# A change to a kernel

A Trainium2 kernel in Tile. Each change is traced through the code before it is run; then its result is given, and at the end why.

## The inputs

From the reference program:

~~~python
kernel_name = 'mk_seq_postln_d2_jaxref_r4_7ae0bc'
~~~

The reference program's inputs, by name, type and shape:

~~~text
L0_attn_x: float32 [2, 1024, 512]
L0_attn_cos: float32 [1024, 32]
L0_attn_sin: float32 [1024, 32]
L0_attn_Wq: float32 [512, 512]
L0_attn_Wk: float32 [512, 512]
L0_attn_Wv: float32 [512, 512]
L0_attn_Wo: float32 [512, 512]
L0_ffn_gate_up_packed: int32 [2816, 64]
L0_ffn_gate_up_scales: float16 [4, 2816]
L0_ffn_down_packed: int32 [512, 176]
L0_ffn_down_scales: float16 [11, 512]
L1_attn_Wq: float32 [32, 512]
L1_attn_Wk: float32 [32, 512]
L1_attn_Wog: float32 [512, 512]
L1_attn_Wig: float32 [512, 512]
L1_attn_Wo: float32 [512, 512]
L1_attn_g_norm_w: float32 [512]
L1_ffn_router_weight: float32 [512]
L1_ffn_router_bias: float32 [1]
L1_ffn_w1: float32 [512, 2048]
L1_ffn_b1: float32 [2048]
L1_ffn_w2: float32 [2048, 512]
L1_ffn_b2: float32 [512]
~~~

## The kernel

This version passes the check below. Parts that the changes do not touch are left out, as marked.

~~~python
import contextlib
from contextlib import ExitStack
import numpy as np
import concourse.bass as bass
import concourse.tile as tile
from concourse import mybir
from concourse._compat import with_exitstack
F32 = mybir.dt.float32
F32R = mybir.dt.float32r
F16 = mybir.dt.float16
BF16 = mybir.dt.bfloat16
I32 = mybir.dt.int32
# ... lines 13 to 15 left out
PSUM = bass.MemoryType.PSUM
DRAM = bass.MemoryType.DRAM
P = 128
B, T, C = 2, 1024, 512
NB = 4
KC = C // P
I_FF = 1408
NI = I_FF // P
DFF = 2048
NF = DFF // P
TOPK = 512
ROW = C + 4
CH = 64
# ... lines 29 to 34 stand in the diff
    same = (tt // CH) == (ii // CH)
    mid = (ii // CH) * CH + CH // 2 - 1
    e1 = np.where(same & (tt > mid) & (tt <= ii), 1.0, 0.0)
# ... lines 38 to 40 left out
    parts = {
        "ident": np.eye(P),
# ... lines 43 to 51 left out
    at, n = {}, 0
    for name, a in parts.items():
        at[name] = (n, a.shape[1])
# ... lines 55 to 58 left out
_TABLE, _AT, _SHIFT = _constants()
@with_exitstack
def body(ctx: ExitStack, tc: tile.TileContext, a: dict, out: bass.AP):
    nc = tc.nc
    cpool = ctx.enter_context(tc.tile_pool(name="const", bufs=1))
    xpool = ctx.enter_context(tc.tile_pool(name="x", bufs=1))
    xtp = ctx.enter_context(tc.tile_pool(name="xT", bufs=1))
    wpool = ctx.enter_context(tc.tile_pool(name="w", bufs=1))
    sp = ctx.enter_context(tc.tile_pool(name="small", bufs=3))
    psum = ctx.enter_context(tc.tile_pool(name="psum", bufs=1, space=PSUM))
    dram = ctx.enter_context(tc.tile_pool(name="dram", bufs=1, space=DRAM))
    rings, turn_of = {"mm": range(4), "acc": range(4, 8)}, {"mm": 0, "acc": 0, "sum": 0, "free": 0}
    def bank(ring, name):
        i = rings[ring][turn_of[ring] % len(rings[ring])]
        turn_of[ring] += 1
        return psum.tile([P, 512], F32, tag=f"bank{i}", name=name)
    def mm_bank(name):
        return bank("mm", name)
    def acc_bank(name):
        return bank("acc", name)
# ... lines 79 to 85 stand in the diff
    def const(name):
        at, n = _AT[name]
        return table[:, at : at + n]
    ident = const("ident")
    def place_w(i, name):
        return wpool.tile([P, KC, C], F32, tag=f"A{i}", name=name)
    Wq, Wk, Wv, Wo = (place_w(i, name) for i, name in enumerate(("Wq", "Wk", "Wv", "Wo")))
    x_row = [xpool.tile([P, 4, ROW], F32, tag=f"x{i}", name=f"x{i}") for i in range(NB)]
    x_t = [x[:, :, :C] for x in x_row]
    def load_w(dst, name):
        nc.sync.dma_start(out=dst, in_=a[name].rearrange("(k p) o -> p k o", p=P))
    def xT_slot(i, name, dtype=F32):
        return xtp.tile([P, KC, 512], dtype, tag=f"xT{i}", name=name)
# ... lines 99 to 110 left out
    for k in range(KC):
        for half in ((slice(0, 256), slice(256, 512)) if k == 0 else (slice(0, 512),)):
            nc.sync.dma_start(out=Wk[:, k, half], in_=a["WkT"][k * P : (k + 1) * P, half])
        for part in ((slice(0, 128), slice(128, 256), slice(256, 512)) if k == 0 else (slice(0, 512),)):
            (nc.sync if part.start == 256 else nc.scalar).dma_start(out=t[:, k, part], in_=src[:, k, part])
    xT = {0: t}
    load_x(0)
    xT[1] = load_xT(1)
    shift = cpool.tile([P, 1], I32, name="shift")
# ... lines 120 to 126 stand in the diff
        nc.gpsimd.tensor_copy(
            x_row[blk][:, :, C:], const("place")[:, 4 * blk : 4 * blk + 4].unsqueeze(2).to_broadcast([P, 4, ROW - C])
        )
    gw = cpool.tile([P, KC], F32, name="gw")
    b1 = cpool.tile([P, NF], F32, name="b1")
    rw = cpool.tile([P, C], F32, name="rw")
    b2 = cpool.tile([P, C], F32, name="b2")
    rb = cpool.tile([P, 1], F32, name="rb")
    wqk = cpool.tile([P, KC, 64], F32, name="wqk")
    def load_rest():
# ... lines 137 to 142 stand in the diff
        nc.sync.dma_start(out=wqk[:, :, 0:32], in_=a["W1qT"].rearrange("(k p) o -> p k o", p=P))
        nc.sync.dma_start(out=wqk[:, :, 32:64], in_=a["W1kT"].rearrange("(k p) o -> p k o", p=P))
    def layernorm(x, mv, eps=1e-5, by=nc.vector):
        n = x.shape[1]
        rs = sp.tile([P, 4], F32, tag="rs", name="rs")
        nc.vector.tensor_scalar_add(rs[:, :n], mv[:, :, 1], eps)
        power = nc.gpsimd.tensor_tensor(rs[:, :n], rs[:, :n], const("mhalf")[:, :n], ALU.pow).ins
        for i in range(n):
            by.tensor_scalar(x[:, i], x[:, i], mv[:, i, 0:1], rs[:, i : i + 1], ALU.subtract, ALU.mult)
        return power
    def row_stats(mv, x):
        st = sp.tile([P, 6], F32, tag="st", name="st")
        nc.vector.bn_stats(st, x)
        nc.vector.bn_aggr(mv, st)
    last_turned = [None]
    def transposed(x, name, room=mm_bank):
        pt = room(name)
        for k in range(KC):
            ins = nc.tensor.transpose(pt[:, k * P : (k + 1) * P], x[:, k * P : (k + 1) * P], ident).ins
        last_turned[0] = ins
        return pt
    def split_tiles(blk):
        i, j = ((2, 2), (1, 0), (0, 1), (2, 2))[blk]
        hi = xT_slot(i, "x1Th", F32R)
        lo = wpool.tile([P, KC, 512], F32R, tag=f"A{j}", name="x1Tl")
        return hi, lo
    def split_quarter(parts, blk, i, room=mm_bank):
        hi, lo = (t[:, :, i * P : (i + 1) * P] for t in parts)
        pt = transposed(x_t[blk][:, i], "x1Tp", room).rearrange("p (k t) -> p k t", k=KC)
        nc.scalar.copy(hi, pt)
        nc.vector.tensor_sub(lo, pt, hi.bitcast(F32))
    def project(ps, lhs, w, start=True, stop=True):
        for k in range(KC):
            nc.tensor.matmul(ps, lhs[:, k], w[:, k], start=start and k == 0, stop=stop and k == KC - 1)
# ... lines 177 to 203 stand in the diff
    def unpack_some(n):
        for _ in range(n):
            job = next(to_unpack, None)
# ... lines 207 to 212 stand in the diff
            e = e.rearrange("p (r c) -> p r c", r=2)
        nc.scalar.activation(e, ps, AF.Relu, scale=-1.0)
        last_elu[0] = nc.scalar.activation(e, e, AF.Exp, scale=-1.0).ins
        anchor[0] = nc.vector.scalar_tensor_tensor(dst, ps, 0.0, e, ALU.max, ALU.add).ins
    ones = wk.tile([P, P], F32, name="ones", bufs=1)
    nc.vector.memset(ones, 1.0)
    idle = bank("acc", "idle")
    for _ in range(8):
        ins = nc.tensor.matmul(idle[:, :P], ones, ones, start=True, stop=True).ins
# ... lines 222 to 224 left out
    def new_pair(name):
        return wk.tile([P, 2, C], F32, tag="kq", name=name, bufs=3)
    pieces_of = lambda t: t.rearrange("p (k c) -> p k c", k=2)
    def sums_of_weights(w, rooms):
        B11, B12, B21, B22 = (w[:, 2 * e : 2 * e + 2, 256 * o : 256 * o + 256] for e in range(2) for o in range(2))
        T1, T2, T4, T3 = (*rooms, B12)[:4]
        for dst, x, y in ((T1, B12, B11), (T2, B22, T1), (T4, B21, T2), (T3, B22, B12)):
            nc.vector.tensor_sub(dst, x, y)
        return T1, T2, T3, T4
    def by_seven(x, w, T, rooms, pairs, ready):
        A11, A12, A21, A22 = (x[:, 2 * e : 2 * e + 2, 256 * t : 256 * t + 256] for t in range(2) for e in range(2))
        B11, B12, B21, B22 = (w[:, 2 * e : 2 * e + 2, 256 * o : 256 * o + 256] for e in range(2) for o in range(2))
        T1, T2, T3, T4 = T
        S1, S2, S3 = rooms
        def product(ps, a, b, first):
            with behind():
                for r in range(2):
                    for k in range(2):
                        ins = nc.tensor.matmul(
                            ps[:, 256 * r : 256 * r + 256], a[:, k, r * P : (r + 1) * P], b[:, k],
                            start=first and r == 0 and k == 0, stop=k == 1, skip_group_check=True,
                        ).ins
            last_pe[0] = ins
            return ps.rearrange("p (r c) -> p r c", r=2)
# ... lines 249 to 252 left out
        c11, c12, c21, c22 = (pairs[t][:, :, 256 * o : 256 * o + 256] for t in range(2) for o in range(2))
# ... lines 254 to 257 left out
        p2 = product(mm_bank("P2"), A12, B21, True)
# ... lines 259 to 264 left out
        p7 = product(side, S3, T3, True)
# ... lines 266 to 280 left out
    slices = lambda t, at, to: [pieces_of(t[:, i]) for i in range(at, to)]
    pairs_of, mv_of, G_of, acc_of, ksum_of = {}, {}, {}, {}, {}
    tile_of = lambda i: slice(i * P, (i + 1) * P)
# ... lines 284 to 307 left out
    def spread_ksum(b):
        sp_ = mm_bank("ksumb")
        with behind():
            last_pe[0] = nc.tensor.matmul(sp_, ones, ksum_of[b], start=True, stop=True).ins
        nc.scalar.copy(ksum_of[b].rearrange("p (j c d) -> p c j d", j=4, c=4), by_heads(sp_))
    by_heads = lambda x: x.rearrange("p (c j d) -> p c j d", c=4, j=4)
# ... lines 314 to 320 stand in the diff
            e = wk.tile([P, C], F32, tag="e", name="qk")
            nc.vector.tensor_mul(e, x, ksum_of[blk // 2])
            z = sp.tile([P, 16], F32, tag="z", name="z", bufs=2)
            nc.vector.tensor_reduce(z, e.rearrange("p (h d) -> p h d", d=32), AX.X, ALU.add)
            nc.vector.tensor_scalar_add(z, z, 1e-6)
            nc.vector.reciprocal(z, z)
            x3 = x.rearrange("p (h d) -> p h d", d=32)
            weighed[0] = nc.vector.tensor_mul(x3, x3, z.unsqueeze(2).to_broadcast([P, 16, 32])).ins
    weighed = [None]
    vkm_of, qT, TG, o_of, parts = {}, {}, {}, {}, []
    def values(b):
        vk = mm_bank("vk")
        with behind():
            for c in range(KC):
                cut = slice(c * P, (c + 1) * P)
# ... lines 336 to 339 left out
        nc.scalar.copy(vkm_of[b], vk.rearrange("p (c d) -> p c d", c=KC))
    def G_rows(b):
        gp = [acc_bank("gp") for _ in range(4)]
        quad = lambda i: slice(32 * i, 32 * i + 32)
        for j in range(4):
            for c in range(KC):
                with behind():
                    last_pe[0] = nc.tensor.matmul(
                        gp[j][quad(c)], vkm_of[b][quad(j), c, quad(j)], Wo[quad(j), c], start=True, stop=True
# ... lines 349 to 362 stand in the diff
        nc.scalar.copy(qT[blk][:, :, tile_of(i)], pt.rearrange("p (k t) -> p k t", k=KC))
    def o_products(blk):
        A11, A12, A21, A22 = (qT[blk][:, 2 * e : 2 * e + 2, 256 * t : 256 * t + 256] for t in range(2) for e in range(2))
        G = G_of[blk // 2]
        B11, _, B21, B22 = (G[:, 2 * e : 2 * e + 2, 256 * o : 256 * o + 256] for e in range(2) for o in range(2))
        (T1, T2, T3, T4), S1 = TG[blk // 2]
        S2 = pieces_of(wk.tile([P, 512], F32, tag="qS", name="qS", bufs=1))
        def product(ps, a, b, first, t, o):
            with behind():
                for r in range(2):
                    for k in range(2):
                        ins = nc.tensor.matmul(
                            ps[:, 256 * r : 256 * r + 256], a[:, k, r * P : (r + 1) * P], b[:, k],
                            start=first and r == 0 and k == 0, stop=k == 1, skip_group_check=True,
                        ).ins
            last_pe[0] = ins
            x = x_t[blk][:, 2 * t : 2 * t + 2, 256 * o : 256 * o + 256]
            nc.vector.tensor_add(x, x, ps.rearrange("p (r c) -> p r c", r=2))
# ... lines 381 to 400 left out
        mv = mv_of[blk] = sp.tile([P, 4, 2], F32, tag="mv", name="mv")
# ... lines 402 to 416 left out
            mv_of[blk] = sp.tile([P, 4, 2], F32, tag="mv", name="mv")
# ... lines 418 to 428 left out
    first = [mm_bank("kp") for _ in range(4)]
# ... lines 430 to 438 left out
    rings.update(mm=(0, 1), sum=(2, 3))
    turn_of.update(mm=0)
    Ts = {"k": sums_of_weights(Wk, slices(Tk, 0, 3))}
# ... lines 442 to 449 left out
        for _ in products:
# ... lines 451 to 467 left out
    job = lambda n: [lambda: unpack_some(n)]
# ... lines 469 to 472 left out
    step = lambda f, *x: [lambda: f(*x)]
    def all_free():
        rings["free"] = rings["mm"]
    for b in range(B):
        i, j = 2 * b, 2 * b + 1
        if b:
            run(
                k_products(i),
                turns(1, 0, 1) + job(1), job(1),
                turns(1, 2, 3) + some_o(1, 1) + job(1), some_o(1, 2) + job(1), some_o(1, 5) + job(1),
            )
        q_ready = [] if b else step(q_weights)
        run(
            k_products(j), [],
# ... lines 487 to 497 stand in the diff
            q_products(i, lambda t: weigh(i, t)), [],
            some_xk(j, 0, 1) + job(1 + b), some_xk(j, 2) + step(spread_ksum, b) + job(1), some_xk(j, 3) + job(1 + b),
        )
        if b == 0:
            xT[2] = load_xT(2)
        split = [step(split_some, n) if b else [] for n in range(4)]
        rings["free"] = (rings["sum"][(turn_of["sum"] + 1) % 2],)
# ... lines 505 to 513 left out
        if b == 0:
            xT[3] = load_xT(3)
# ... lines 516 to 519 left out
    late = mv_of[3]
    unpack_some(1000)
    sg = wk.tile([KC * FG, P], F32, name="sg", bufs=1)
    nc.gpsimd.tensor_copy(sg, gus)
# ... lines 524 to 532 stand in the diff
        if 0 in part:
            xT[blk] = xT_tile("x2T")
        for i in part:
            pt = transposed(x_t[blk][:, i], "x2Tp")
            nc.scalar.copy(xT[blk][:, :, i * P : (i + 1) * P], pt.rearrange("p (k t) -> p k t", k=KC))
        return last_turned[0]
    def logits(b, room):
        lT = mm_bank("lT")
        for k in range(KC):
            for g in range(2):
                with tc.issue_after(last_turned[0]):
                    last_turned[0] = nc.tensor.matmul(
                        lT[64 * g : 64 * g + 64], wqk[:, k], xT[2 * b + g][:, k], start=k == 0, stop=k == KC - 1
                    ).ins
        nc.scalar.copy(room, lT)
        return room
    def turned_logits(lT):
        lp = mm_bank("lp")
        for i in range(4):
            last_turned[0] = nc.tensor.transpose(lp[:, i * P : (i + 1) * P], lT[:, i * P : (i + 1) * P], ident).ins
        return lp
    class Gates:
        def __init__(self, lp, rooms):
# ... lines 556 to 569 left out
            nc.vector.tensor_reduce(den, q, AX.X, ALU.add)
            nc.vector.reciprocal(den, den)
            nc.vector.tensor_mul(q, q, den.unsqueeze(2).to_broadcast([P, 8, 32]))
        def decayed(self, kd, e):
            ep = mm_bank("ep")
            ins = nc.tensor.matmul(
                ep[:, :256], const("suf"), self.l.rearrange("p i d -> p (i d)"), start=True, stop=True
            ).ins
            nc.scalar.activation(e.rearrange("p i d -> p (i d)"), ep[:, :256], AF.Exp)
# ... lines 579 to 687 stand in the diff
                rs = roots[blk] = sp.tile([P, 4], F32, tag="rs", name="rs")
                nc.vector.tensor_scalar_add(rs, mv[:, :, 1], 1e-5)
                nc.gpsimd.tensor_tensor(rs, rs, const("mhalf"), ALU.pow)
# ... lines 691 to 789 stand in the diff
            n = int(np.prod(shape))
            x = big[:, at : at + n]
            if len(shape) == 1:
                return x
            return x.rearrange(f"p ({' '.join(names)}) -> p {' '.join(names)}", **dict(zip(names, shape)))
        def part(i, shape, name=None):
            return shaped(2048 * i, shape)
        gsums = [part(i, [2, KC, 256]) for i in range(3)]
        W1oT = part(3, [4, 512])
        kd_room, o_room = shaped(8192, [8, 32]), shaped(9216, [KC, 512])
# ... lines 800 to 807 left out
        def sums_of_gate():
            nc.vector.tensor_add(gS1, gA21, gA22)
            nc.vector.tensor_sub(gS2, gS1, gA11)
            nc.vector.tensor_sub(gS3, gA11, gA21)
            nc.vector.tensor_sub(gS4, gA12, gS2)
# ... lines 813 to 845 stand in the diff
    load_w(W1o, "W1oT")
    nc.sync.dma_start(out=w1, in_=a["w1"].rearrange("(k p) f -> p k f", p=P))
    jk = ctx.enter_context(tc.tile_pool(name="jk", bufs=2))
    s3 = ctx.enter_context(ExitStack())
    wk = s3.enter_context(tc.tile_pool(name="s3", bufs=1))
    NJ = NF // 2
# ... lines 852 to 858 left out
    new_state = lambda: wk.tile([P, C], F32, tag="S", name="S", bufs=3)
# ... lines 860 to 869 left out
    def scores(blk, gates, beside=None):
        if blk not in fronts:
# ... lines 872 to 892 left out
        sc = mm_bank("sc")
# ... lines 894 to 897 left out
        A = wk.tile([P, 4, P], F32, tag="A3", name="A3")
# ... lines 899 to 901 left out
        b, tiles = blk // 2, range(3 if blk % 2 else 4)
# ... lines 903 to 905 left out
        up = mm_bank("up3")
# ... lines 907 to 942 left out
                sq = jk.tile([P, 512], F32, tag="junk", name="sq")
# ... lines 944 to 950 left out
        ms = inv[blk] = sp.tile([P, 4], F32, tag="ms3", name="ms3")
        nc.vector.tensor_scalar(ms, mp[:, :4], 1.0 / C, 1e-5, ALU.mult, ALU.add)
        nc.gpsimd.tensor_tensor(ms, ms, const("mhalf"), ALU.pow)
# ... lines 954 to 976 left out
        def end(e):
            half = u.rearrange("p (m e) t -> p m e t", e=2)[:, :, e]
            if e == 0:
                nc.scalar.activation(half, half, AF.Silu)
            for m in range(2):
                f = 2 * m + e
                ins = nc.vector.scalar_tensor_tensor(
                    u[:, f], oT[blk][:, f], gw[:, f : f + 1], u[:, f], ALU.mult, ALU.mult
                ).ins
            return ins
        one, two = acc_bank("go"), acc_bank("go")
        p1 = product(one, gA11, x, 0, True)
        yield
        p5 = product(two, gS1, gT1, 0, True)
# ... lines 991 to 995 left out
        c11, c12, c21, c22 = (c[:, :, e, s] for e in range(2) for s in range(2))
# ... lines 997 to 999 left out
        p2 = lambda: nc.vector.tensor_add(c11, c11, product(acc_bank("go"), gA12, oT[blk], 0, True)).ins
        p7 = lambda: nc.vector.tensor_add(c22, c22, product(one, gS3, x, 1, False)).ins
        p3 = lambda: product(two, gS4, oT[blk], 1, False)
# ... lines 1003 to 1020 left out
        B11, B12, B21, B22 = (W1o.rearrange("p (m e) (o c) -> p m e o c", e=2, o=2)[:, :, e, o] for e in range(2) for o in range(2))
        Ts = [W1oT[:, i].rearrange("p (m c) -> p m c", m=2) for i in range(4)]
        for dst, x, y in ((Ts[0], B12, B11), (Ts[1], B22, Ts[0]), (Ts[3], B21, Ts[1]), (Ts[2], B22, B12)):
            nc.vector.tensor_sub(dst, x, y)
        return (B11, B21, B22), Ts
    def sums_of_u():
        A = uT[0].rearrange("p (m e) (s t) -> p m e s t", e=2, s=2)
        A11, A12, A21, A22 = (A[:, :, e, s] for s in range(2) for e in range(2))
# ... lines 1029 to 1031 left out
        ins = nc.vector.tensor_sub(A21, A11, A21).ins
        return (A11, A12, A21, A22), (S1, S2), ins
    def finish_by_seven(blk, u, w):
        (A11, A12, A21, A22), (S1, S2) = u
        (B11, B21, B22), (T1, T2, T3, T4) = w
# ... lines 1037 to 1051 left out
        grow, p2, side = acc_bank("grow3"), mm_bank("P2"), mm_bank("P7")
# ... lines 1053 to 1065 left out
        steps = [(i, n) for i in range(4) for n in range(4)]
# ... lines 1067 to 1071 left out
        mv = sp.tile([P, 4, 2], F32, tag="mv", name="mv")
# ... lines 1073 to 1077 left out
    def scored_rows(blk, mv=None):
        if mv is None:
            mv = sp.tile([P, 4, 2], F32, tag="mv", name="mv")
# ... lines 1081 to 1085 left out
            junk = jk.tile([P, C], F32, tag="junk", name="junk")
# ... lines 1087 to 1105 left out
        cnt = sp.tile([P, 8, 3], F32, tag="cnt", name="cnt", bufs=1)
# ... lines 1107 to 1110 left out
            cmp = jk.tile([P, T], BF16, tag="junk", name="cmp")
# ... lines 1112 to 1126 left out
        rows = []
# ... lines 1128 to 1139 left out
        mv = sp.tile([P, 4, 2], F32, tag="mv", name="mv")
# ... lines 1141 to 1144 left out
    def fetch(b, room=None):
        xs = xT_tile("xs")
        room = room or xT_tile("xsT")
# ... lines 1148 to 1153 left out
        T = room.rearrange("p (i k) (h t) -> p i k h t", k=2, h=2)
        T1, T2, T3, T4 = (T[:, i // 2, :, i % 2] for i in range(4))
        B11, B12, B21, B22 = x[:, :2, :256], x[:, :2, 256:], x[:, 2:, :256], x[:, 2:, 256:]
# ... lines 1157 to 1166 left out
        (B11, B21, B22), (T1, T2, T3, T4) = xs
# ... lines 1168 to 1170 left out
        def product(w, g, x):
            ps = either_bank("hp")
            with tc.issue_after(last_hp[0]) if last_hp[0] else contextlib.nullcontext():
                for j in range(2):
                    for k in range(2):
                        ins = nc.tensor.matmul(
                            ps[:, 256 * j : 256 * j + 256], w[:, k, 2 * g + j], x[:, k], start=k == 0, stop=k == 1
                        ).ins
            last_hp[0] = ins
            return ps.rearrange("p (j t) -> p j t", j=2)
# ... lines 1181 to 1207 left out
        room = w34.tile([P, 4, NJ, 256], F32, tag="w1", name="w2sums")
        T1, T2, T4 = (room[:, i] for i in range(3))
# ... lines 1210 to 1242 left out
        def add(ps, x, w, r):
            for j in range(NJ):
                nc.tensor.matmul(
                    ps[:, 256 * r : 256 * r + 256], x(r, j), w(j), start=j == 0, stop=j == NJ - 1
                )
        def product(x, w):
            ps = either_bank("yp")
            for r in range(2):
                add(ps, x, w, r)
            return ps
# ... lines 1253 to 1270 left out
                    junk = jk.tile([P, C], F32, tag="junk", name="junk")
# ... lines 1272 to 1280 left out
            stats = sp.tile([P, 8, 6], F32, tag="stats", name="stats", bufs=2)
            parts = {}
            def to_x(i, half, y, n=256):
                k = parts[i] = parts.get(i, -1) + 1
                at = 256 * half
                if n < 256:
                    at += 128 * (k - 1)
                x = xs[:, i, at : at + n]
                nc.vector.scalar_tensor_tensor(x, y, weight[:, i : i + 1], x, ALU.mult, ALU.add)
                nc.vector.bn_stats(stats[:, 2 * i + k], x)
# ... lines 1291 to 1368 left out
        now.squares(range(4), jk.tile([P, C], F32, tag="junk", name="junk"))
# ... lines 1370 to 1372 left out
    for blk in range(NB):
# ... lines 1374 to 1382 left out
                lT = logits(1, jk.tile([P, 512], F32, tag="junk", name="lT"))
# ... lines 1384 to 1400 left out
                            last_3[0] = gates.decayed(kd_room, jk.tile([P, 8, 32], F32, tag="junk", name="e3"))
# ... lines 1402 to 1451 left out
    _, xs = fetch(0)
# ... lines 1453 to 1456 left out
    wk = ctx.enter_context(tc.tile_pool(name="s4", bufs=2))
# ... lines 1458 to 1461 left out
    room = xT_tile("row")
# ... lines 1463 to 1465 left out
    later = []
    def rank_some(n):
        for _ in range(n):
# ... lines 1469 to 1473 left out
        later[1] = sums_of_x(later[1], x_room(0, "xsums"))
# ... lines 1475 to 1484 left out
    def get(name):
        return np.asarray(inputs[name])
# ... lines 1487 to 1525 left out
~~~

## The check

Each version is built for the chip and then run in the instruction-level simulator with its race detector on. The run must end, and the outputs must be finite and agree with the reference within bounds. A version can fail by a data race, a semaphore race, a deadlock, NaN or inf, wrong values, a read of memory that it has not written, or a refusal by the build. The simulator fills memory that was never written with NaN and refuses most reads of bytes that still belong to an earlier tile. Tile gives a tile its slot at its first write; tiles of one tag take their slots in the order in which the code first writes them, while other ready work may be reordered; a deadlock over slots is found when the kernel is built.

## Change 1, to the kernel above

~~~diff
--- before.py
+++ after.py
@@ -29,6 +29,7 @@
 FG = 2 * NI
 CODE = -(1 << 31) + 0x0E000000
 UNIT = 2.0**14
+TINY = 2.0**-60
 def _constants():
     t = np.arange(P)
     tt, ii = t[:, None], t[None, :]
@@ -79,7 +80,16 @@
     fp4 = ctx.enter_context(ExitStack())
     wfp4 = fp4.enter_context(tc.tile_pool(name="wfp4", bufs=1))
     wgu = wpool.tile([P, KC, 2 * I_FF], F32R, tag="big", name="wgu")
-    wdn = wfp4.tile([P, NI, C], F32, name="wdn")
+    wdn, wdn_parts = {}, (0, 3, 7, NI)
+    staged = [
+        wfp4.tile([P, to - at, C], F32, tag=f"wdn{i}", name=f"staged{i}")
+        for i, (at, to) in enumerate(zip(wdn_parts, wdn_parts[1:]))
+    ]
+    def wdn_group(g):
+        i = sum(g >= at for at in wdn_parts[1:])
+        if i not in wdn:
+            wdn[i] = wfp4.tile([P, wdn_parts[i + 1] - wdn_parts[i], C], F32R, tag=f"wdn{i}", name=f"wdn{i}")
+        return wdn[i][:, g - wdn_parts[i]]
     gus = wfp4.tile([KC * FG, P], F16, name="gus")
     scale = wfp4.tile([P, KC * FG], F32, name="scale")
     table = cpool.tile([P, _TABLE.shape[1]], F32, name="table")
@@ -120,7 +130,7 @@
     nc.sync.dma_start(out=shift, in_=a["shift"])
     nc.sync.dma_start(out=table, in_=a["table"])
     load_x(1)
-    load_w(wdn[:, 3:7], "WqT")
+    load_w(staged[1], "WqT")
     load_w(Wv, "WvT")
     load_w(Wo, "WoT")
     for blk in range(NB):
@@ -137,6 +147,7 @@
         load_x(2)
         load_x(3)
         nc.sync.dma_start(out=gus, in_=a["gus"].rearrange("k (f p) -> (k f) p", p=P))
+        ratios_of_down()
         nc.sync.dma_start(out=gw, in_=a["gw"])
         nc.sync.dma_start(out=b1, in_=a["b1"])
         nc.sync.dma_start(out=rb, in_=a["rb"].to_broadcast([P, 1]))
@@ -177,27 +188,22 @@
     s1 = ctx.enter_context(ExitStack())
     wk = s1.enter_context(tc.tile_pool(name="s1", bufs=2))
     dq = s1.enter_context(tc.tile_pool(name="dq", bufs=2))
-    def unpack(dst, packed, scales, n):
+    def unpack(dst, packed, n):
         pk = dq.tile([P, 704], I32, tag="pk", name="pk")[:, :n]
         src = bass.AP(packed.tensor, packed.offset, [packed.ap[0], (0, 8), packed.ap[1]])
         nc.sync.dma_start(out=pk, in_=src)
         nc.vector.tensor_scalar(pk, pk, shift, 3, ALU.logical_shift_left, ALU.arith_shift_right)
         nc.vector.tensor_scalar(pk, pk, CODE, None, ALU.bitwise_and)
         half = pk.bitcast(F16).rearrange("p (n two) -> p n two", two=2)[:, :, 1]
-        if scales is None:
-            nc.scalar.activation(dst, half, AF.Copy, scale=UNIT)
-        else:
-            sc = dq.tile([P, C], F16, tag="sc", name="sc")[:, :n]
-            nc.sync.dma_start(out=sc, in_=scales.to_broadcast([P, n]))
-            nc.vector.scalar_tensor_tensor(dst, half, UNIT, sc, ALU.mult, ALU.mult)
+        nc.scalar.activation(dst, half, AF.Copy, scale=UNIT)
     def unpacking():
         n = 704
         for j in range(2 * I_FF // n):
             cut = slice(j * n, (j + 1) * n)
             for g in range(KC):
-                yield wgu[:, g, cut], a["gu"][16 * g : 16 * (g + 1), cut], None, n
+                yield wgu[:, g, cut], a["gu"][16 * g : 16 * (g + 1), cut], n
         for g in (*range(3, NI), *range(3)):
-            yield wdn[:, g], a["dn"][16 * g : 16 * (g + 1), :], a["dns"][g : g + 1, :], C
+            yield wdn_group(g), a["dn"][16 * g : 16 * (g + 1), :], C
     to_unpack = unpacking()
     last_elu = [None]
     anchor = [None]
@@ -207,6 +213,24 @@
             if job is not None:
                 with tc.issue_after(anchor[0]):
                     unpack(*job)
+    steps_of_dn = dram.tile([NI, C], F32, name="steps")
+    def nonzero(x, room):
+        nc.vector.tensor_scalar(room, x, 0.0, TINY, ALU.is_equal, ALU.mult)
+        nc.vector.tensor_add(room, room, x)
+    def ratios_of_down():
+        n = 4 * (NI - 1)
+        rows = a["dns"].rearrange("g (c p) -> (g c) p", p=P)
+        raw = wk.tile([n, 2, P], F16, name="dn_raw", bufs=1)
+        for i in range(2):
+            nc.sync.dma_start(out=raw[:, i], in_=rows[4 * i : 4 * i + n])
+        s = wk.tile([n, 2, P], F32, name="dn_scale", bufs=1)
+        r = wk.tile([n, P], F32, name="dn_ratio", bufs=1)
+        nonzero(raw, s)
+        nc.vector.reciprocal(r, s[:, 1])
+        nc.vector.tensor_mul(r, r, s[:, 0])
+        to = steps_of_dn.rearrange("g (c p) -> (g c) p", p=P)
+        nc.sync.dma_start(out=to[:n], in_=r)
+        nc.sync.dma_start(out=to[n:], in_=s[n - 4 :, 1])
     def elu1(dst, ps):
         e = wk.tile([P, C], F32, tag="e", name="e")
         if len(ps.shape) == 3:
@@ -314,7 +338,7 @@
     def q_weights():
         for k in range(KC):
             with tc.issue_after(last_elu[0]):
-                nc.scalar.copy(Wq[:, k].rearrange("p (j c d) -> p c j d", j=4, c=4), by_heads(wdn[:, 3 + k]))
+                nc.scalar.copy(Wq[:, k].rearrange("p (j c d) -> p c j d", j=4, c=4), by_heads(staged[1][:, k]))
     def weigh(blk, t):
         for r in range(2):
             x = pairs_of["q", blk][t][:, r]
@@ -349,14 +373,14 @@
                     ).ins
         for c in range(KC):
             nc.scalar.copy(G_of[b][:, c], gp[c])
-        room = wdn[:, 7:11] if b == 0 else place_w(3, "TG")
+        room = staged[2] if b == 0 else place_w(3, "TG")
         rooms = slices(room, 0, 3)
         if b:
             rooms.append(pieces_of(wk.tile([P, 512], F32, tag="qT3", name="T3", bufs=1)))
         TG[b] = sums_of_weights(G_of[b], rooms), pieces_of(room[:, 3])
     def turned(blk, i):
         if i == 0:
-            qT[blk] = wdn[:, 3:7] if blk < 2 else xT_slot(blk % 2, "qT")
+            qT[blk] = staged[1] if blk < 2 else xT_slot(blk % 2, "qT")
         with behind():
             pt = transposed(pairs_of["q", blk][i // 2][:, i % 2], "qTp", acc_bank)
         last_pe[0] = last_turned[0]
@@ -487,11 +511,11 @@
             some_xk(i, 0, 1) + job(2), some_xk(i, 2) + job(1) + q_ready, some_xk(i, 3) + job(1), job(1 + b),
         )
         if b == 0:
-            Ts["q"] = sums_of_weights(Wq, slices(wdn, 0, 3))
+            Ts["q"] = sums_of_weights(Wq, slices(staged[0], 0, 3))
         else:
             Tq = place_w(1, "Tq")
             for n in range(3):
-                nc.scalar.copy(Tq[:, n], wdn[:, n])
+                nc.scalar.copy(Tq[:, n], staged[0][:, n])
             Ts["q"] = (*slices(Tq, 0, 2), Ts["q"][2], *slices(Tq, 2, 3))
             S_rooms[0] = pieces_of(Tq[:, 3])
         run(
@@ -524,9 +548,14 @@
     pg = mm_bank("pg")
     nc.tensor.transpose(pg[:, : KC * FG], sg, ident[: KC * FG, : KC * FG])
     nc.scalar.copy(scale, pg[:, : KC * FG])
+    spare_scale = wk.tile([P, KC * FG], F32, name="gu_scale", bufs=1)
+    nonzero(scale, spare_scale)
+    nc.vector.tensor_copy(scale, spare_scale)
+    nc.vector.reciprocal(spare_scale[:, FG:], scale[:, FG:])
+    nc.vector.tensor_mul(scale[:, : (KC - 1) * FG], scale[:, : (KC - 1) * FG], spare_scale[:, FG:])
     nc.scalar.activation(sp.tile([P, 16], F32, tag="z", name="first", bufs=2)[:, :1], ident[:, :1], AF.Silu)
     s1.close()
-    free = iter([1, 2, 0] * 4)
+    free = iter([1, 0, 2] * 4)
     def xT_tile(name):
         return xT_slot(next(free), name)
     def turn(blk, part=range(4)):
@@ -579,109 +608,91 @@
             self.kd = kd
             nc.vector.tensor_mul(kd, e, self.k)
             return ins
+    ACT, DVE, POOL = mybir.EngineType.Activation, mybir.EngineType.DVE, mybir.EngineType.Pool
     with tc.tile_pool(name="s2", bufs=1) as wk2:
-        NP = (NI - 1) // 2
-        rooms = [[wk2.tile([P, 512], F32, name=f"{n}{i}") for n in ("gate", "up")] for i in range(2)]
-        spare, junk = b2, rw
-        extra = [wk2.tile([P, 3, 512], F32, name="h_even")]
-        T1, T2, T4 = (wk2.tile([P, NP, 256], F32, name=f"T{i}") for i in (1, 2, 4))
-        S = wk2.tile([P, NP, 2, P], F32, name="S")
-        rooms.append([T4.rearrange("p j c -> p (j c)")[:, i * 512 : (i + 1) * 512] for i in range(2)])
-        extra.append(wk2.tile([P, 3, 512], F32, name="h_odd"))
-        halves = wdn[:, : 2 * NP].rearrange("p (j e) (o c) -> p j e o c", e=2, o=2)
-        B11, B12, B21, B22 = (halves[:, :, e, o] for e in range(2) for o in range(2))
-        def sums_of_wdn():
-            for dst, x, y in ((T1, B12, B11), (T2, B22, T1), (T4, B21, T2), (B12, B22, B12)):
-                for j in (slice(0, 3), slice(3, NP)):
-                    yield nc.gpsimd.tensor_sub(dst[:, j], x[:, j], y[:, j])
-        def scaled_sums(f, parts, gate, up, by_three, beside=None):
-            ins = None
-            for k in range(KC):
-                for acc, at, name in ((gate, f, "gatep"), (up, NI + f, "upp")):
-                    ps = mm_bank(name)
-                    with ExitStack() if ins is None else tc.issue_after(ins):
-                        for x in parts:
-                            ins = nc.tensor.matmul(
-                                ps, wgu[:, k, at * P : (at + 1) * P], x[:, k], start=x is parts[0], stop=x is parts[1]
-                            ).ins
-                    s = scale[:, k * FG + at : k * FG + at + 1]
-                    if k == 0:
-                        nc.scalar.activation(acc, ps, AF.Copy, scale=s)
-                    elif k == KC - 1 and acc is up and by_three:
-                        third = (spare, junk)[f % 2]
-                        nc.scalar.activation(third, ps, AF.Copy, scale=s)
-                        nc.gpsimd.tensor_add(acc, acc, third)
+        junk = rw
+        ratio = wk2.tile([P, NI, C], F32, name="ratio")
+        for g in range(NI):
+            nc.sync.dma_start(out=ratio[:, g], in_=steps_of_dn[g : g + 1, :].to_broadcast([P, C]))
+        silu = wk2.tile([P, 512], F32, name="silu")
+        whole = wk2.tile([P, 512], F32, name="whole")
+        halves = [[wk2.tile([P, 512], F32R, name=f"h{n}{i}") for n in ("hi", "lo")] for i in range(3)]
+        last = turn_of["acc"]
+        y_banks = [4 + (last + i) % 4 for i in (2, 3, 0, 1)]
+        chunk_banks = [(2, 3), (0, 1), tuple(y_banks[2:])]
+        def bank_tile(i, name):
+            return psum.tile([P, 512], F32, tag=f"bank{i}", name=name)
+        def in_two(ps, pairs, start, stop):
+            for n, (w, x) in enumerate(pairs):
+                nc.tensor.matmul(
+                    ps, w, x, start=start and n == 0, stop=stop and n == 1, skip_group_check=True
+                )
+        parts_of = {0: parts}
+        class Chunk:
+            def __init__(self, n, banks):
+                self.n, self.f, self.parts = n, n % NI, parts_of[n // NI]
+                self.ps = [bank_tile(i, name) for i, name in zip(banks, ("gatep", "upp"))]
+            def product(self, e, k):
+                at = e * NI + self.f
+                w = wgu[:, k, at * P : (at + 1) * P]
+                in_two(self.ps[e], [(w, x[:, k]) for x in self.parts], k == 0, k == KC - 1)
+            def end(self, e, k, by):
+                at = k * FG + e * NI + self.f
+                s, ps = scale[:, at : at + 1], self.ps[e]
+                if k < KC - 1:
+                    if by is ACT:
+                        nc.scalar.activation(ps, ps, AF.Copy, scale=s)
                     else:
-                        last = nc.vector.scalar_tensor_tensor(acc, ps, s, acc, ALU.mult, ALU.add).ins
-                with tc.issue_after(ins):
-                    ins = beside(k) or ins
-            return ins, last
-        class Hidden:
+                        nc.vector.tensor_scalar(ps, ps, s, None, ALU.mult)
+                elif e == 0:
+                    nc.scalar.activation(silu, ps, AF.Silu, scale=s)
+                else:
+                    nc.vector.scalar_tensor_tensor(whole, ps, s, silu, ALU.mult, ALU.mult)
+                    hi, lo = halves[self.n % 3]
+                    nc.gpsimd.tensor_copy(hi, whole)
+                    nc.gpsimd.tensor_sub(lo, whole, hi.bitcast(F32))
+            def step(self, e, k, by):
+                self.product(e, k)
+                self.end(e, k, by)
+        class Normed:
             def __init__(self, blk):
-                i, j = ((0, 1), (2, 2), (1, 0), (0, 1))[blk]
-                self.rooms = xT_slot(i, "h"), place_w(j, "h"), extra[blk % 2]
-            def chunk(self, f):
-                return self.rooms[f // 4][:, f % 4]
-            def block(self, e, s):
-                return lambda j: self.chunk(2 * j + e).rearrange("p (r s t) -> p r s t", s=2, t=P)[:, :, s]
-            def last(self, s):
-                return self.block(0, s)(NP)
-        of_S = lambda j: S[:, j]
-        last_p = [None]
-        def down(h, y_of):
-            A11, A12, A21, A22 = (h.block(e, s) for s in range(2) for e in range(2))
-            def whole(name, x, w, tail=None):
-                ps = acc_bank(name)
-                for r in range(2):
-                    cut = ps[:, 256 * r : 256 * r + 256]
-                    for j in range(NP):
-                        yield
-                        last_p[0] = nc.tensor.matmul(
-                            cut, x(j)[:, r], w[:, j], start=j == 0, stop=j == NP - 1 and tail is None
-                        ).ins
-                    if tail is not None:
-                        yield
-                        last_p[0] = of_last(cut, r, *tail, start=False)
-                return ps.rearrange("p (r c) -> p r c", r=2)
-            def of_last(cut, r, s, o, start):
-                return nc.tensor.matmul(
-                    cut, h.last(s)[:, r], wdn[:, NI - 1, 256 * o : 256 * o + 256], start=start, stop=True
-                ).ins
-            def sums(op, dst, x, y):
-                for j in range(NP):
-                    ins = nc.gpsimd.tensor_tensor(dst(j), x(j), y(j), op).ins
-                return ins
-            sums(ALU.add, of_S, A21, A22)
-            p1 = yield from whole("P1", A11, B11)
-            c11, c12, c21, c22 = y_of()
-            nc.scalar.copy(c21, p1)
-            p2 = yield from whole("P2", A12, B21, (0, 0))
-            nc.vector.tensor_add(c11, c21, p2)
-            p5 = yield from whole("P5", of_S, T1)
-            nc.vector.tensor_add(c12, c21, p5)
-            ins = sums(ALU.subtract, of_S, of_S, A11)
-            with tc.issue_after(ins):
-                ins = sums(ALU.subtract, A21, A11, A21)
-            with tc.issue_after(ins):
-                sums(ALU.subtract, A12, A12, of_S)
-            p4 = yield from whole("P4", A22, T4, (1, 0))
-            nc.vector.tensor_add(c21, c21, p4)
-            p6 = yield from whole("P6", of_S, T2)
-            nc.vector.tensor_add(c12, c12, p6)
-            nc.vector.tensor_add(c21, c21, p6)
-            p7 = yield from whole("P7", A21, B12)
-            nc.vector.tensor_add(c22, c12, p7)
-            nc.vector.tensor_add(c21, c21, p7)
-            p3 = yield from whole("P3", A12, B22, (0, 1))
-            nc.vector.tensor_add(c12, c12, p3)
-            p8 = acc_bank("P8")
-            for r in range(2):
+                self.blk = blk
+                self.ms = sp.tile([P, 4], F32, tag="ms", name="ms")
+                self.mv = sp.tile([P, 4, 2], F32, tag="mv", name="mv")
+                self.y = place_w(3, "y")
+                self.ps = {}
+            def product(self, i, g):
+                if g == 0:
+                    self.ps[i] = bank_tile(y_banks[i], "yp")
+                ps = self.ps[i]
+                in_two(
+                    ps, [(x[:, tile_of(i)], wdn_group(g)) for x in halves[(self.blk * NI + g) % 3]], g == 0, g == NI - 1
+                )
+                nc.vector.tensor_tensor(self.y[:, i] if g == NI - 1 else ps, ps, ratio[:, g], ALU.mult)
+            def squares(self, part, junk=junk):
+                for i in part:
+                    nc.scalar.activation(junk, self.y[:, i], AF.Square, accum_out=self.ms[:, i : i + 1])
+            def power(self):
+                ms = self.ms
+                nc.gpsimd.tensor_scalar(ms, ms, 1.0 / C, 1e-6, ALU.mult, ALU.add)
+                nc.gpsimd.tensor_tensor(ms, ms, const("mhalf"), ALU.pow)
+            def to_x(self, part):
+                for i in part:
+                    x = x_t[self.blk][:, i]
+                    nc.scalar.activation(self.y[:, i], self.y[:, i], AF.Copy, scale=self.ms[:, i : i + 1])
+                    nc.gpsimd.tensor_add(x, x, self.y[:, i])
+            def stats(self, i):
+                row_stats(self.mv[:, i], x_t[self.blk][:, i])
+            def norm(self):
+                norm_tiles(self.blk, self.mv, range(4))
+            def rest(self):
+                for i in range(4):
+                    x = x_t[self.blk][:, i]
+                    nc.vector.scalar_tensor_tensor(x, self.y[:, i], self.ms[:, i : i + 1], x, ALU.mult, ALU.add)
                 yield
-                last_p[0] = of_last(p8[:, 256 * r : 256 * r + 256], r, 1, 1, start=True)
-            nc.vector.tensor_add(c22, c22, p8.rearrange("p (r c) -> p r c", r=2))
-        def take(pieces, n):
-            for _ in range(n):
-                next(pieces, None)
+                for i in range(4):
+                    row_stats(self.mv[:, i], x_t[self.blk][:, i])
+                layernorm(x_t[self.blk], self.mv)
         roots = {}
         def norm_tiles(blk, mv, part):
             if blk not in roots:
@@ -691,99 +702,102 @@
             for i in part:
                 x = x_t[blk][:, i]
                 nc.gpsimd.tensor_scalar(x, x, mv[:, i, 0:1], roots[blk][:, i : i + 1], ALU.subtract, ALU.mult)
-        class Normed:
-            def __init__(self, blk):
-                self.blk = blk
-                self.ms = sp.tile([P, 4], F32, tag="ms", name="ms")
-                self.mv = sp.tile([P, 4, 2], F32, tag="mv", name="mv")
-            def room(self):
-                self.y = place_w(3, "y")
-                y = self.y.rearrange("p (r s) (o c) -> p s o r c", s=2, o=2)
-                return [y[:, s, o] for s in range(2) for o in range(2)]
-            def squares(self, part, junk=junk):
-                for i in part:
-                    nc.scalar.activation(junk, self.y[:, i], AF.Square, accum_out=self.ms[:, i : i + 1])
-            def power(self):
-                ms = self.ms
-                nc.gpsimd.tensor_scalar(ms, ms, 1.0 / C, 1e-6, ALU.mult, ALU.add)
-                return nc.gpsimd.tensor_tensor(ms, ms, const("mhalf"), ALU.pow).ins
-            def scaled(self):
-                for i in range(4):
-                    nc.scalar.activation(self.y[:, i], self.y[:, i], AF.Copy, scale=self.ms[:, i : i + 1])
-            def to_x(self, part):
-                for i in part:
-                    x = x_t[self.blk][:, i]
-                    nc.gpsimd.tensor_add(x, x, self.y[:, i])
-            def stats(self):
-                for i in range(4):
-                    row_stats(self.mv[:, i], x_t[self.blk][:, i])
-            def norm(self, part):
-                norm_tiles(self.blk, self.mv, part)
-            def steps(self):
-                return {
-                    0: lambda: (self.squares(range(4)), self.power()),
-                    1: lambda: (self.scaled(), self.to_x(range(4))),
-                    4: self.stats,
-                    7: lambda: self.norm(range(4)),
-                }
-            def rest(self):
-                for i in range(4):
-                    x = x_t[self.blk][:, i]
-                    nc.vector.scalar_tensor_tensor(x, self.y[:, i], self.ms[:, i : i + 1], x, ALU.mult, ALU.add)
-                yield
-                for i in range(4):
-                    row_stats(self.mv[:, i], x_t[self.blk][:, i])
-                layernorm(x_t[self.blk], self.mv)
-        rings["acc"] = [4 + (turn_of["acc"] + i) % 4 for i in (2, 3)]
-        rings["mm"] = [i for i in range(8) if i not in rings["acc"]]
-        wsums = sums_of_wdn()
-        now, pieces = None, iter(())
-        for blk in range(NB):
-            h = Hidden(blk)
-            for f in range(NI):
-                if f == 0 and blk:
-                    with tc.issue_after(hm):
-                        take(pieces, 1)
-                gate, up = rooms[f % 3 if blk == 0 else (f + blk - 1) % 2]
-                if f == 8:
-                    if blk < NB - 1:
-                        coming = split_tiles(blk + 1)
-                    else:
-                        Wig = place_w(0, "Wig")
-                        load_w(Wig, "WigT")
-                def quarter(k):
-                    if k % 2 and f in (8, 9):
-                        i = 2 * (f - 8) + k // 2
-                        if blk < NB - 1:
-                            split_quarter(coming, blk + 1, i)
-                        else:
-                            turn(0, (i,))
-                        return last_turned[0]
-                by_three = f % 2 == 1 or f >= 8 if blk == 0 else f >= 8 and blk < NB - 1
-                with tc.issue_after(mm) if blk or f else ExitStack():
-                    mm, st = scaled_sums(f, parts, gate, up, by_three, quarter)
-                sl = nc.scalar.activation(gate, gate, AF.Silu).ins
-                hm = nc.gpsimd.tensor_mul(h.chunk(f), up, gate).ins
-                with tc.issue_after(mm), tc.issue_after(st), tc.issue_after(hm), tc.issue_after(sl):
-                    if blk == 0 and f in (0, 2, 4, 6):
-                        norm_tiles(3, late, (f // 2,))
-                    for _ in range((1, 5, 1, 1)[f] if blk == 1 and f < 4 else 0):
-                        next(wsums)
-                    if blk > 1 and f in old_steps:
-                        old_steps[f]()
-                    if blk and f in (1, 4, 7):
-                        take(pieces, {1: 22, 4: 32, 7: 24}[f])
-                        mm = last_p[0]
-                    if blk == NB - 1 and f == 9:
-                        now.squares(range(4))
-                        now.power()
-            parts = coming
-            old, now = now, Normed(blk)
-            pieces = down(h, now.room)
-            if blk > 0:
-                old_steps = old.steps()
-        Wog = place_w(2, "Wog")
-        load_w(Wog, "WogT")
+        normed, coming = {}, {}
+        def y_pair(m, half):
+            blk, g = divmod(m, NI)
+            if blk not in normed:
+                normed[blk] = Normed(blk)
+            for i in (2 * half, 2 * half + 1):
+                normed[blk].product(i, g)
+        def x2_tile(blk, i, name_bank):
+            if i == 0:
+                xT[blk] = xT_tile("x2T")
+            pt = transposed(x_t[blk][:, i], "x2Tp", name_bank)
+            nc.scalar.copy(xT[blk][:, :, tile_of(i)], pt.rearrange("p (k t) -> p k t", k=KC))
+        def split(blk, i, name_bank):
+            if i == 0:
+                parts_of[blk] = split_tiles(blk)
+            split_quarter(parts_of[blk], blk, i, name_bank)
+        turned_in, later = {}, {}
+        for blk in range(NB - 1):
+            first = 4 if blk == 0 else NI * blk + 6
+            for i in range(4):
+                turned_in[first + i] = lambda room, blk=blk, i=i: split(blk + 1, i, room)
+        for n, (blk, i) in {32: (0, 0), 33: (0, 1), 34: (0, 2), 35: (0, 3), 39: (1, 0), 40: (1, 1), 41: (1, 2), 42: (1, 3)}.items():
+            turned_in[n] = lambda room, blk=blk, i=i: x2_tile(blk, i, room)
+        def add(n, half, job):
+            later.setdefault((n, half), []).append(job)
+        for b in range(NB - 1):
+            n = NI * (b + 1)
+            of = lambda f, b=b: lambda: f(normed[b])
+            add(n + 2, 1, of(lambda y: y.squares((0, 1))))
+            add(n + 3, 0, of(lambda y: (y.squares((2, 3)), y.power())))
+            add(n + 3, 1, of(lambda y: y.to_x((0,))))
+            add(n + 4, 0, of(lambda y: y.to_x((1,))))
+            add(n + 4, 1, of(lambda y: y.to_x((2,))))
+            add(n + 5, 0, of(lambda y: y.to_x((3,))))
+            for i in range(4):
+                add(n + 5 + (i + 1) // 2, (i + 1) % 2, of(lambda y, i=i: y.stats(i)))
+            add(n + 7, 1, of(lambda y: y.norm()))
+        for i in range(4):
+            add(3 + i, 1, lambda i=i: norm_tiles(3, late, (i,)))
+        def load_gate():
+            nonlocal_w["Wig"] = place_w(0, "Wig")
+            load_w(nonlocal_w["Wig"], "WigT")
+        def load_other_gate():
+            nonlocal_w["Wog"] = place_w(1, "Wog")
+            load_w(nonlocal_w["Wog"], "WogT")
+        nonlocal_w = {}
+        add(25, 1, load_gate)
+        add(36, 1, load_other_gate)
+        LAST = NB * NI
+        with tc.manual_schedule(engines={mybir.EngineType.PE, ACT, DVE, POOL}):
+            chunks = {n: Chunk(n, chunk_banks[n]) for n in range(3)}
+            for k in range(KC):
+                for n in range(3):
+                    chunks[n].step(0, k, ACT)
+                    chunks[n].step(1, k, DVE)
+            taken = False
+            for n in range(3, LAST + 1):
+                if n < LAST:
+                    chunks[n] = Chunk(n, chunk_banks[n % 2 if n > 3 else 1])
+                new, old = chunks.get(n), chunks.get(n - 1) if n > 3 else None
+                for half in range(2):
+                    if old:
+                        old.step(0, 2 + half, ACT)
+                    if new and not (taken and half == 0):
+                        new.step(0, half, ACT)
+                    if old:
+                        old.step(1, 2 + half, DVE)
+                    if new:
+                        new.step(1, half, ACT)
+                    if new and taken and half == 0:
+                        new.step(0, half, ACT)
+                    for m, part in {(3, 0): ((0, 0), (0, 1)), (3, 1): ((1, 0),)}.get(
+                        (n, half), ((n - 2, 0),) if half else ((n - 3, 1),)
+                    ):
+                        y_pair(m, part)
+                    if n == LAST and half == 0:
+                        pl = bank_tile(chunk_banks[1 - n % 2][0], "lT")
+                        for k in range(KC):
+                            for g in range(2):
+                                nc.tensor.matmul(
+                                    pl[64 * g : 64 * g + 64], wqk[:, k], xT[g][:, k], start=k == 0, stop=k == KC - 1
+                                )
+                        nc.scalar.copy(silu, pl)
+                    taken = half == 1 and n in turned_in
+                    if taken:
+                        turned_in[n](lambda name: bank_tile(chunk_banks[(n - 1) % 2][0], name))
+                    for job in later.get((n, half), ()):
+                        job()
+            y_pair(LAST - 2, 1)
+            lp = bank_tile(chunk_banks[1 - LAST % 2][1], "lp")
+            for i in range(4):
+                last_turned[0] = nc.tensor.transpose(lp[:, tile_of(i)], silu[:, tile_of(i)], ident).ins
+            y_pair(LAST - 1, 0)
+            y_pair(LAST - 1, 1)
+        now = normed[NB - 1]
+        Wig, Wog = nonlocal_w["Wig"], nonlocal_w["Wog"]
         big = wpool.tile([P, 4 * 2048 + 3072], F32, tag="big", name="big")
         def shaped(at, shape):
             names = "abc"[: len(shape)]
@@ -813,33 +827,15 @@
         def x_sum(blk):
             nc.vector.tensor_sub(gT1, xT[blk][:, :, 256:], xT[blk][:, :, :256])
         rings["mm"], rings["acc"] = range(4), range(4, 8)
-        with tc.issue_after(st):
-            for _ in old.rest():
-                pass
-        for n, steps in enumerate((11, 12, 10, 12, 10, 10, 14)):
-            with tc.issue_after(mm), tc.issue_after(hm):
-                take(pieces, 3)
-            if n == 3:
-                with tc.issue_after(last_p[0]):
-                    lp = turned_logits(lT)
-                gate_rooms = [
-                    x[:, i * 256 : (i + 1) * 256].rearrange("p (i d) -> p i d", d=32) for x in (b2, rw) for i in range(2)
-                ]
-                gates = Gates(lp, gate_rooms[:3])
-            with tc.issue_after(mm), tc.issue_after(hm), tc.issue_after(last_turned[0]):
-                take(pieces, steps - 3)
-            if n < 2:
-                turn(1, (2 * n, 2 * n + 1))
-            if n == 2:
-                lT = logits(0, rooms[1][0])
-            if n == 3:
-                sums_of_gate()
-            if n == 4:
-                with tc.issue_after(last_p[0]):
-                    gates.decayed(kd_room, gate_rooms[3])
-                x_sum(0)
+        gate_rooms = [
+            x[:, i * 256 : (i + 1) * 256].rearrange("p (i d) -> p i d", d=32) for x in (b2, rw) for i in range(2)
+        ]
+        gates = Gates(lp, gate_rooms[:3])
+        sums_of_gate()
+        gates.decayed(kd_room, gate_rooms[3])
+        x_sum(0)
         ending = now.rest()
-        W1o = place_w(1, "W1o")
+        W1o = place_w(2, "W1o")
     fp4.close()
     w34 = ctx.enter_context(tc.tile_pool(name="w34", bufs=1))
     w1 = w34.tile([P, KC, DFF], F32, name="w1")
~~~

### Trace

1. The hunks in order.
 - `TINY` is a new constant.
 - `wdn` becomes three tags `wdn0..2` (3, 4 and 4 groups). They first hold F32 `staged` tiles, then F32R tiles made in `wdn_group`.
 - The WqT load goes to `staged[1]`.
 - `load_rest` calls `ratios_of_down`.
 - `unpack` loses its scales and the tag `sc`.
 - DRAM tile `steps` and tiles `dn_raw`, `dn_scale` and `dn_ratio` are new.
 - `q_weights`, `room`, `qT` and `Tq` now use `staged`.
 - `scale` is turned into ratios through `gu_scale`, and the order in `free` changes.
 - Phase s2 is rewritten with `Chunk`, `Normed`, fixed banks and `manual_schedule` on PE, ACT, DVE and POOL.
 - The logits and `lp` move into that loop. `Wog` moves to A1 and `W1o` to A2.

2. Down ratios. `rows` has 44 rows and n = 40. `raw[:, 0]` takes rows 0..39 and `raw[:, 1]` takes rows 4..43, which is one group later. `r` is s_g/s_(g+1) for g = 0..9, and `to[n:]` takes `s[36:40, 1]`, rows 40..43, the last group's own scale. Both parts of `steps` are written before `ratio` reads them. The multiplications give ((p0·r0+p1)·r1+...)·s10, which is the wanted sum. Zero scales are replaced by 2^-60, so no reciprocal is infinite. The place of the `load_rest()` call is left out.

3. Gate and up ratios. `spare_scale[:, FG:]` is 1/s_k for k = 1..3, and `scale[:, : 66]` is multiplied by it. k = 3 keeps s3. `end` multiplies after every k, so the algebra is the same as in step 2.

4. Can a matmul add onto a PSUM value that ACT or DVE has rescaled? The Trainium skill's PSUM page says such writes leave `has_written` alone. The first matmul (`start=True`) sets the bits over all 512 columns, and later ones have `start=False`. The accumulation is right. Each `ps` fills its own bank, so no other group clears its bits.

5. Staged tags. `unpacking` yields 4·4 = 16 gate/up jobs, then groups 3..10, then 0..2. A first write to the new `wdn1` waits for every read of `staged[1]` (`q_weights`, `qT[0]`, `qT[1]`). The old code wrote the same bytes at the same job. Several `run` lists that fix the job counts are left out, so whole-tile coverage cannot be counted here.

6. Space. s2 before: 8192 + 12288 + 15360 + 5120 = 40960 B. After: 22528 + 2048 + 2048 + 12288 = 38912 B. s1 drops 2048 B for `sc` and gains 512 + 1024 + 512 + 352 = 2400 B. That growth is small, and the whole total cannot be formed.

7. Operand rules. `ps` is read by ACT and DVE only. Pool handles `whole`, `hi` and `lo`, which are all in SBUF. `ratio` is in SBUF, so the DVE multiply has one PSUM input. PSUM writes are 4-byte. The matmul operands `wgu`, `wdn` and `halves` are all F32R.

8. Loop, first trips. Chunks 0, 1 and 2 use banks (2,3), (0,1) and `y_banks[2:]`, and all k finish before the loop. At n = 3 chunk 3 takes `chunk_banks[1]` = (0,1) and `old` is None. `y_pair(0,0)` and `y_pair(0,1)` then take the y banks; chunk 2 has finished with two of them. At n = 4 chunk 4 takes (2,3), and `old` = 3 does k = 2 in half 0 and k = 3 in half 1. Only in half 1 are the banks of `old` finished.

9. `halves`, middle trip. Chunk m is written at n = m+1, half 1, and its last read is `y_pair(m,1)` at n = m+3, half 0. Chunk m+3 reuses the pair at n = m+4, half 1. The rotation by three is sufficient.

10. `turned_in` bank. The call comes with `half == 1`, after `old.step(0, 3)` and `old.step(1, 3)`, and takes `chunk_banks[(n - 1) % 2][0]`, the finished gate bank of `old`. The next chunk takes that bank after the ACT and DVE reads. Nothing accesses the old gate tile afterwards.

11. Last trip, n = LAST = 44. `new` is None and `old` = chunk 43. 43 is odd and above 3, so its `ps` are `chunk_banks[1]` = banks 0 and 1. Half 0 performs `old.step(0, 2)` and `old.step(1, 2)`, then `y_pair(41, 1)`, and then the branch `if n == LAST and half == 0`. Which bank does `pl` take? `chunk_banks[1 - n % 2][0]` with n = 44 is `chunk_banks[1][0]`, bank 0. That is chunk 43's gate bank, and k = 3 of that gate is still to come.

12. Could bank 0 be released anyway? The psum pool has `bufs=1` and the tag is `bank0`. Chunk 43's gate tile is released after all its accessors, among them the matmuls and the Silu of `old.step(0, 3)` in half 1. Those matmuls stand behind `pl`'s matmuls in the PE program, and `manual_schedule` names PE, so the order is the written one. `pl`'s first matmul waits for a slot whose release needs a later PE instruction. This is a cycle, and nothing in the printed loop breaks it.

13. The same placement has a second effect. `nc.scalar.copy(silu, pl)` in half 0 is followed in half 1 by `nc.scalar.activation(silu, ps, AF.Silu, scale=s)` for chunk 43. The transposes after the loop then read `silu` as logits and would find gate values. That would give wrong values if the program could be built. The later `lp` in `chunk_banks[1][1]`, bank 1, comes after chunk 43's up part and is free.

14. Remaining places. `logits` inputs: x2T of block 0 is made at n = 32..35 and of block 1 at 39..42, both before 44. `wqk` is loaded earlier. The tail `y_pair(42,1)`, `(43,0)` and `(43,1)` completes every group.

15. Weighing. The slot cycle on `bank0` holds on every schedule, because PE keeps program order, and it is met while the kernel is built. The overwritten `silu` is also certain but would show only in a run. The uncounted `staged` lifetimes are merely possible. The forecast is a deadlock over the bank 0 slot, found at build.

Verdict before the run: it deadlocks (chance of passing: 4 in 100).

### Result

The version deadlocked.

~~~text
DeadlockException: Deadlock detected!
Tile cnt_4805 (needed by I-4806, InstMemset from kernel.py::1103) is waiting for a slot of tag 'cnt' (without tag= or offset=, a tile's tag is its name) of pool 'small' (bufs=1); all of that tag's slots are held by cnt_4359.
Tile w20_4747 (needed by I-4751, InstDMACopy from kernel.py::1457) is waiting for a slot of tag 'A0' of pool 'w' (bufs=1); all of that tag's slots are held by Wig_2609.
Tile W1o_3561 (needed by I-3568, InstDMACopy from kernel.py::106) is waiting for a slot of tag 'A2' of pool 'w' (bufs=1); all of that tag's slots are held by x1Tl_2744.
Tile w21_4748 (needed by I-4752, InstDMACopy from kernel.py::1457) is waiting for a slot of tag 'A1' of pool 'w' (bufs=1); all of that tag's slots are held by Wog_3146.
Tile big_3538 (needed by I-3552, InstTensorTensor from kernel.py::823) is waiting for a slot of tag 'big' (without tag= or offset=, a tile's tag is its name) of pool 'w' (bufs=1); all of that tag's slots are held by wgu_78.
Tile go_3616 (needed by I-3618, InstMatmult from kernel.py::963) is waiting for a slot of tag 'bank6' of pool 'psum' (bufs=1); all of that tag's slots are held by yp_3112.
Tile lT_3490 (needed by I-3491, InstMatmult from kernel.py::784) is waiting for a slot of tag 'bank0' of pool 'psum' (bufs=1); all of that tag's slots are held by gatep_3438.
Tile x2T_3603 (needed by I-3637, InstTensorCopy from kernel.py::566) is waiting for a slot of tag 'xT2' of pool 'xT' (bufs=1); all of that tag's slots are held by x1Th_2743.
If the tiles on a line above must be live at the same time, raise bufs= for their tag or give some of them another tag.
  line 1518, in kernel: with tile.TileContext(nc) as tc:
~~~

## Trying a fix

Steps 11 and 12 found this: lT_3490, first written by the matmul I-3491 at line 784, waits for bank0, held by gatep_3438, chunk 43's gate. Moving the logits block to half 1 also cures step 13's overwritten silu; another bank alone would not.

~~~diff
--- before.py
+++ after.py
@@ -778,5 +778,5 @@
                     ):
                         y_pair(m, part)
-                    if n == LAST and half == 0:
+                    if n == LAST and half == 1:
                         pl = bank_tile(chunk_banks[1 - n % 2][0], "lT")
                         for k in range(KC):
~~~

In half 1 both k = 3 steps of chunk 43 precede the lT matmuls, so bank 0 can be released, and the logits enter silu after its last gate reader. The other waits listed, such as A2 behind x1Tl_2744 and xT2 behind x1Th_2743, depend on chunk 43 finishing and should clear. No space is added. The uncounted staged lifetimes and left-out later phases could still hide a second fault. Chance of passing: 88 in 100.

The patched version passed the check.

The pass confirms that chunk 43's k = 3 work can finish and that the other waits in the message clear with it; it was a run of the check, not of a chip. The patch cures the fault. It gives up the place of the logits matmuls before chunk 43's k = 3 products. A free bank with another SBUF room for the copy would be another place to mend.

## Why change 1 failed

The deciding rule is that for a tag with `bufs=1` a tile's first write waits for the last access of the previous tile of its tag. Under `manual_schedule` on PE, when that first write is itself on PE, none of those accesses may hang on PE work written after it. The rule comes from the code and the message. Before the change, `lT` and `lp` came through `mm_bank` in the ring, and this phase had no `manual_schedule`.

The rule for the hidden value fault is that a copy kept for later readers needs a tile that nothing writes in between. The failing build never ran that far, so the wrong values were not seen.

On a chip. The build stops while the instructions are being ordered, so no program exists and nothing reaches a chip.

The trace in hindsight. The forecast was right, and by the true cause. Steps 11 and 12 decided it: bank 0 computed for n = 44, then the release placed behind `pl` in PE order. The recounts agree: 40960 B and 38912 B for s2, 2048 B against 2400 B in s1, 44 rows of down scales with n = 40. Step 1 puts `lp` in the loop; it stands after the loop, inside the same `manual_schedule` block. Step 13's second fault is real in the printed code, and the patched version puts the copy after chunk 43's last use of `silu`. Step 5 left the `staged` lifetimes open, step 2 the place of `load_rest()`, and step 6 the total space. The patched version changes none of these and passed, so all three held in the check, although the left-out lines still cannot be counted here.

To carry over. When a hand-ordered schedule with fixed PSUM banks inserts an extra tile, compute the bank index for that trip. Then check that no access of the bank's previous tile stands behind, or waits for, work that itself comes after the new tile's first write in an engine's fixed order. Check the same for the SBUF tile that receives its copy, and that nothing writes it again before its last reader.
